# A change to a kernel

A Trainium2 kernel in raw Bass. Each change is traced through the code before it is run; then its result is given, and at the end why.

## The inputs

From the reference program:

~~~python
kernel_name = 'mk_prb_d1_jaxref_r4_a6d52a'
~~~

The reference program's inputs, by name, type and shape:

~~~text
L0_attn_x: float32 [1, 4096, 256]
L0_attn_Wq: float32 [256, 256]
L0_attn_bq: float32 [256]
L0_attn_Wk: float32 [256, 256]
L0_attn_bk: float32 [256]
L0_attn_Wv: float32 [256, 256]
L0_attn_bv: float32 [256]
L0_attn_Wo: float32 [256, 256]
L0_attn_bo: float32 [256]
L0_attn_gamma: float32 [256]
L0_attn_beta: float32 [256]
L0_attn_W1: float32 [256, 1024]
L0_attn_b1: float32 [1024]
L0_attn_W2: float32 [1024, 256]
L0_attn_b2: float32 [256]
L0_ffn_gate_w: float32 [8, 256]
L0_ffn_gate_b: float32 [8]
L0_ffn_up_w: float32 [8, 816, 256]
L0_ffn_up_b: float32 [8, 816]
L0_ffn_gp_w: float32 [8, 816, 256]
L0_ffn_gp_b: float32 [8, 816]
L0_ffn_down_w: float32 [8, 256, 816]
L0_ffn_down_b: float32 [8, 256]
~~~

## The kernel

This version passes the check below. Parts that the changes do not touch are left out, as marked.

~~~python
import concourse.bass as bass
from concourse import mybir
from collections import namedtuple
from contextlib import ExitStack
import numpy as np
F32, F32R = mybir.dt.float32, mybir.dt.float32r
I32, U32 = mybir.dt.int32, mybir.dt.uint32
ALU, ACT, AX = mybir.AluOpType, mybir.ActivationFunctionType, mybir.AxisListType
ds = bass.ds
P = 128
S, D, H, DH, WIN = 4096, 256, 8, 32, 64
KC = D // P
F1 = 4 * D
FC1 = F1 // P
E, F = 8, 816
NT = S // P
GT = 4
YB = 4
XB = 4
FILLS = 6
GN = GT * P
NG = S // GN
WT = GT + 1
WN = WT * P
PADROWS = S + 2 * WIN
BT = 2 * P
NB = (2 * S - E) // BT + E
SLOTS = NB * BT
REC = D + 2
FCH = 7
FR = F - (FCH - 1) * P
GRW = WIN + FR
GUC = 2 * KC * P
GUW = (FCH - 1) * GUC + KC * GRW
DWW = FCH * D
ROWS_AT = 4
DV = 4
GA = 3
BIW = 2 * FCH
EPS = 1e-5
SCALE = float(DH) ** -0.5
FAR = 1e30
C_ID, C_TRI, C_ONE, C_REV, C_TOK, C_BLK = 0, P, 2 * P, 3 * P, 3 * P + E, 3 * P + E + NT
C_EPS = C_BLK + NB
C_HOT = C_EPS + 1
C_W = C_HOT + 1
C_MID, C_LAST, C_FIRST = C_W, C_W + 2 * P, C_W + 4 * P
C_ALL = C_W + 6 * P
# ... lines 49 to 64 left out
V = [f"V{j}" for j in range(WT)]
LEAD = ["XT0", "XT1", "XT2", "Q0", "Q1", "K0", "K1", "K2", "K3"] + V
TURN = (["Y0", "O0", "XT0", "A0", "Y1", "O1", "XT1", "V0", "A1", "Y2", "O2", "XT2", "K0", "V1", "A2", "Q0", "Q1", "O3",
         "K1", "K2", "K3", "A3", "Y3", "V2", "V3", "V4", "X0", "X1"] + [f"F{c}" for c in range(FC1)])
FIRST = ["C", "BO"] + [u for u in TURN if u[0] != "Y"]
LAST = [u for u in TURN if u not in LEAD]
TAIL = [f"Y{j}" for j in range(GT)]
SEGMENTS = dict(lead=LEAD, first=FIRST, mid=TURN, last=LAST, tail=TAIL)
HI = ("X",)
assert all(len(uses) % 2 == 0 for uses in SEGMENTS.values())
Turn = namedtuple("Turn", "seg g f")
LEADING, OPENING, CLOSING, TRAILING = Turn("lead", 0, 0), Turn("first", 0, 0), Turn("last", NG - 1, NG - 2), Turn("tail", NG, NG - 1)
def uses_before(turn, count):
    lead, opening, middle = count(LEAD), count(FIRST), count(TURN)
    if turn.seg == "lead":
        return 0
    if turn.seg == "first":
        return lead
    if turn.seg == "tail":
        return lead + opening + (NG - 2) * middle + count(LAST)
    return turn.f * middle + lead + opening
def m_use(name, turn):
    n = SEGMENTS[turn.seg].index(name)
    return n % 2, uses_before(turn, lambda uses: len(uses) // 2) + n // 2
def hi_use(name, turn):
    def rounded(uses):
        return sum(u.startswith(HI) for u in uses)
    uses = SEGMENTS[turn.seg]
    return uses_before(turn, rounded) + rounded(uses[:uses.index(name)])
PAIRS = 4
def tile_at(turn, j):
    return 0 if turn.seg == "lead" else turn.g * GT + j
ROUTE_EXP, ROUTE_PICKS = 14, 15
ROUTE_SLOTS = 23
SMALL = 9
def program(nc, x, wq, wk, wv, wo, w1, w2, gate, rows, cols, gu_rec, dw_rec, bi_rec, const, out):
    xn_dram = nc.dram_tensor("xn_dram", (PADROWS, D), F32, kind="Internal").ap()
    xs_dram = nc.dram_tensor("xs_dram", (SLOTS, REC), F32, kind="Internal").ap()
    y_dram = nc.dram_tensor("y_dram", (2 * S, D), F32, kind="Internal").ap()
    with ExitStack() as ctx:
        def sems(names):
            return [ctx.enter_context(nc.semaphore(n)) for n in names.split()]
        def phase():
            stack = ExitStack()
            def tile(name, shape, dtype=F32):
                return stack.enter_context(nc.sbuf_tensor(name, [P, *shape] if isinstance(shape, list) else shape, dtype))
            return stack, tile
        bank = [ctx.enter_context(nc.psum_tensor(f"bank{i}", [P, 512], F32)) for i in range(8)]
# ... lines 113 to 174 left out
        xr = tile("xr", [2, 2, REC])
        raw_dw = tile("raw_dw", [2, DWW])
        bias = tile("bias", [2, BIW])
        assert 2 * GUW <= 3 * 2 * KC * D + WT * D + 2 * KC * WN
        gu_s = tile("gu_s", [2, 2, GUW], F32R)
        dw_s = tile("dw_s", [2, 2, DWW], F32R)
        ht = tile("ht", [2, 2, FCH, BT], F32R)
        xt_h, xt_l = (tile(n, [2, KC, BT], F32R) for n in ("xt_h", "xt_l"))
        gs, hf = (tile(n, [4, BT]) for n in ("gs", "hf"))
        ys = tile("ys", [2, 2, D])
        dest = tile("dest", [4], U32)
        wgt = tile("wgt", [2, 2])
        third.close()
        fourth, tile = phase()
        yg = tile("yg", [YB, 2, GT, D])
        fourth.close()
        const_loaded, small_loaded, zrec_ready, xs_filled, pads_filled = sems("const_loaded small_loaded zrec_ready xs_filled pads_filled")
        wraw_loaded = sems("wraw_loaded_0 wraw_loaded_1")
        wraw_hi, wraw_split = sems("wraw_hi wraw_split")
        xg_loaded = sems("xg_loaded_0 xg_loaded_1 xg_loaded_2 xg_loaded_3")
        xn_stored = sems("xn_stored_0 xn_stored_1")
        stats6, stats_ready, sd_ready, rstd_ready, xn_ready, xn_kept = sems("stats6 stats_ready sd_ready rstd_ready xn_ready xn_kept")
        xt_full, xt_copied, gate_full = sems("xt_full xt_copied gate_full")
        route, route_exp, slots_ready, counts_kept, starts_ready, slot_step = sems("route route_exp slots_ready counts_kept starts_ready slot_step")
        staged, = sems("staged")
        scattered = sems("scattered_0 scattered_1")
        win_loaded, xres_loaded = sems("win_loaded xres_loaded")
        m_full, m_free = sems("m_full_0 m_full_1"), sems("m_free_0 m_free_1")
        m_hi, = sems("m_hi")
        s_full, masked = sems("s_full masked")
        t_full, t_free = sems("t_full_0 t_full_1"), sems("t_free_0 t_free_1")
        nbq_ready, probs_ready, share_kept, share_ready = sems("nbq_ready probs_ready share_kept share_ready")
        pre_ready, ln6, ln_stats, ln_sd, ln_rstd, scaled, x2_ready, x2_half, x2_summed = sems(
            "pre_ready ln6 ln_stats ln_sd ln_rstd scaled x2_ready x2_half x2_summed")
        gelu_hi, gelu_split = sems("gelu_hi gelu_split")
        gu_loaded, dw_loaded, bi_loaded, xr_loaded = (sems(f"{n}_0 {n}_1") for n in ("gu_loaded", "dw_loaded", "bi_loaded", "xr_loaded"))
        gu_hi, gu_hi_act, gu_split, dw_hi, dw_split, dw_split_pool = sems("gu_hi gu_hi_act gu_split dw_hi dw_split dw_split_pool")
        ct_full, ct_hi, ct_split = sems("ct_full ct_hi ct_split")
        gu_full, gs_ready, z_ready, hf_ready, hhi_ready, h_split, pad_low, pad_high = sems("gu_full gs_ready z_ready hf_ready hhi_ready h_split pad_low pad_high")
        y_full, y_ready, y_kept = sems("y_full y_ready y_kept")
        y_sent = sems("y_sent_0 y_sent_1")
        yg_loaded = sems("yg_loaded_0 yg_loaded_1 yg_loaded_2 yg_loaded_3")
        sum_1, sum_2, out_stored = sems("sum_1 sum_2 out_stored")
        x_g = x.rearrange("(g t p) d -> g p t d", t=GT, p=P)
        out_g = out.rearrange("(g t p) d -> g p t d", t=GT, p=P)
        DENSE = [(wq, wq_s, KC, D), (wk, wk_s, KC, D), (wv, wv_s, KC, D), (w1, w1_s, KC, F1), (w2, w2_s, FC1, D)]
        passed = dict(zip((mybir.EngineType.SP, mybir.EngineType.Pool, mybir.EngineType.DVE), sems("passed_sp passed_pool passed_dve")))
        def one(ap):
            return ap.rearrange("p o d -> p (o d)")
        def spread(ap, shape):
            return ap.rearrange("p (n o) -> p n o", o=1).to_broadcast(shape)
        def across(ap, shape):
            return ap.rearrange("p (o n) -> p o n", o=1).to_broadcast(shape)
        def wait_first_done(eng):
            for stored in xn_stored:
                eng.wait_ge(stored, 16 * NG // 2)
            eng.wait_ge(xn_kept, NG)
            eng.wait_ge(gate_full, NG + 2)
            eng.wait_ge(wraw_split, len(DENSE))
        def wait_dense_done(eng):
            b, n = m_use("Y3", TRAILING)
            eng.wait_ge(m_free[b], n + 1)
            for k in range(2):
                eng.wait_ge(scattered[k], 16 * NT)
        def ring(c):
            return c % 3 if c < FCH - 1 else 3
        def before(b, c):
            n = FCH * b + (c - 2 if 3 <= c < FCH - 1 else c - 3 if c < 3 else 0)
            return None if isinstance(b, int) and n <= 0 else n
        def settle(eng):
            eng.sem_inc(passed[eng.engine])
        def through(b, p, n):
            return (b - p) * (n // 2) + n
        def blocks_of(eng, body):
            body(0, 0)
            body(1, 1)
            with eng.Fori(0, (NB - 3) // 2) as i:
                body(i * 2 + 2, 0)
                body(i * 2 + 3, 1)
            body(NB - 1, (NB - 1) % 2)
        def gu_cols(c):
            return slice(c * GUC, (c + 1) * GUC if c < FCH - 1 else GUW)
        def turns_of(eng, turn):
            turn(OPENING)
            with eng.Fori(0, NG - 2) as f:
                turn(Turn("mid", f + 1, f))
            turn(CLOSING)
        block = ctx.enter_context(nc.Block())
        @block.sync
        def _(sp):
# ... lines 265 to 275 left out
            sp.wait_ge(zrec_ready, 2)
            sp.dma_start(xn_dram[0:WIN, :], zrec[0:WIN, 0:D]).then_inc(pads_filled, 16)
            sp.dma_start(xn_dram[WIN + S:PADROWS, :], zrec[0:WIN, 0:D]).then_inc(pads_filled, 16)
            def store_xn(g):
                sp.wait_ge(xn_ready, g * GT + GT)
                sp.dma_start(xn_dram[g * GN + WIN:(g + 1) * GN + WIN, :].rearrange("(t p) d -> p t d", p=P), xg[:, g % XB]).then_inc(xn_stored[g % 2], 16)
            def load_again(g):
                sp.wait_ge(xn_stored[g % 2], 16 * (g // 2 + 1))
                sp.wait_ge(xn_kept, g + 1)
                sp.wait_ge(xt_full, g + 1)
                sp.dma_start(xg[:, g % XB], x_g[g + XB]).then_inc(xg_loaded[g % XB], 16)
            def fill(n):
                rows_at = n * (SLOTS // P // FILLS)
                sp.dma_start(xs_dram.rearrange("(n p) c -> p n c", p=P)[:, rows_at:rows_at + SLOTS // P // FILLS, :],
                             across(zrec[:, :], [P, SLOTS // P // FILLS, REC])).then_inc(xs_filled, 16)
            assert SLOTS // P % FILLS == 0
            def load_group(g):
                sp.dma_start(xwin[:, :, :], xn_dram[ds(g * GN, WN), :].rearrange("(t p) d -> p t d", p=P)).then_inc(win_loaded, 16)
            def load_residual(g):
                sp.dma_start(xres[:, :, :], x_g[ds(g, 1)].rearrange("o p t d -> p (o t) d")).then_inc(xres_loaded, 16)
# ... lines 296 to 309 left out
            sp.wait_ge(m_full[b], n + 1)
            settle(sp)
            load_group(1)
            def load_record(dst, records, b, loaded):
                e = sp.value_load(blk_e[0:1, ds(b, 1)], min_val=0, max_val=E - 1)
                new = sp.value_load(blk_e[0:1, ds(b + NB, 1)], min_val=0, max_val=1)
                sp.dma_start(dst, records[ds(e, 1)].rearrange("o p w -> p (o w)"), cond=new).then_inc(loaded, 16)
            def load_gu(b, p, wait=True):
                if wait:
                    sp.wait_ge(gu_split, (b - 1) * FCH)
                settle(sp)
                load_record(raw_gu[:, p], gu_rec, b, gu_loaded[p])
            def load_rows_of(b, p, wait=True):
                if wait:
                    sp.wait_ge(ct_full, b - 1)
                    settle(sp)
                    sp.wait_ge(y_kept, (b - 1) * 2)
                    settle(sp)
                sp.dma_start(xr[:, p], xs_dram[ds(b * BT, BT), :].rearrange("(t p) c -> p t c", p=P)).then_inc(xr_loaded[p], 16)
            def load_dw(b, p, wait=True):
                if wait:
                    sp.wait_ge(dw_split, (b - 1) * DV)
                    settle(sp)
                    sp.wait_ge(dw_split_pool, (b - 1) * (FCH - DV))
                settle(sp)
                load_record(raw_dw[:, p], dw_rec, b, dw_loaded[p])
            def load_bias(b, p, wait=True):
                if wait:
                    sp.wait_ge(z_ready, (b - 1) * FCH)
                settle(sp)
                load_record(bias[:, p], bi_rec, b, bi_loaded[p])
# ... lines 341 to 388 left out
            def load_rows(g, p):
                for k in range(2):
                    sp.dma_start(yg[:, p, k], y_dram[ds(g * GN + k * S, GN), :].rearrange("(t p) d -> p t d", p=P)).then_inc(yg_loaded[p], 16)
            def store_out(g):
                sp.wait_ge(sum_2, g + 1)
                settle(sp)
                sp.dma_start(out_g[ds(g, 1)].rearrange("o p t d -> p (o t) d"), xn[:, ds(g * GT, GT), :]).then_inc(out_stored, 16)
            for g in range(YB):
# ... lines 397 to 403 left out
            sp.wait_ge(out_stored, 16 * NG)
        @block.gpsimd
        def _(pool):
            def load_dense(n):
                src, _, chunks, width = DENSE[n]
                if n >= 2:
                    pool.wait_ge(wraw_split, n - 1)
                pool.dma_start(wraw[:, n % 2, 0:chunks * width].rearrange("p (c n) -> p c n", c=chunks),
                               src.rearrange("(c p) n -> p c n", p=P)).then_inc(wraw_loaded[n % 2], 16)
            load_dense(0)
            nc.gpsimd.memset(zrec[:, :], 0.0).then_inc(zrec_ready, 1)
            pool.wait_ge(zrec_ready, 1)
            nc.gpsimd.iota(zrec[:, D:D + 1].bitcast(I32), [[0, 1]], base=2 * S, channel_multiplier=1).then_inc(zrec_ready, 1)
            for n, (_, dst, chunks, width) in enumerate(DENSE):
                if n + 1 < len(DENSE):
# ... lines 419 to 421 left out
                hi, lo = (dst[:, part].rearrange("p c n -> p (c n)") for part in range(2))
                nc.gpsimd.tensor_copy(hi, w).then_inc(wraw_hi, 1)
                pool.wait_ge(wraw_hi, n + 1)
                nc.gpsimd.tensor_tensor(lo, w, hi.bitcast(F32), ALU.subtract).then_inc(wraw_split, 1)
            done = [0]
            def follow(ins):
                done[0] += 1
                ins.then_inc(slot_step, 1)
                pool.wait_ge(slot_step, done[0])
# ... lines 431 to 433 left out
            for n in range(5):
                dst, ahead = other[n % 2], 1 << n
                follow(nc.gpsimd.tensor_tensor(dst[:, ahead:NT, :], src[:, ahead:NT, :], src[:, 0:NT - ahead, :], ALU.add))
                follow(nc.gpsimd.tensor_copy(dst[:, 0:ahead, :], src[:, 0:ahead, :]))
                src = dst
            follow(nc.gpsimd.tensor_tensor(rt[11][:, :, :], src[:, :, :], rt[5][:, :, :], ALU.subtract))
            follow(nc.gpsimd.tensor_tensor(rt[11][:, :, :], rt[11][:, :, :], rt[3][:, :, :], ALU.add))
            pool.wait_ge(starts_ready, 1)
            follow(nc.gpsimd.tensor_tensor(rt[11][:, :, :], rt[11][:, :, :], across(r8[4][:, :], big), ALU.add))
            for k, sel in enumerate((rt[2], rt[6])):
                follow(nc.gpsimd.tensor_tensor(fold[:, :, :], rt[11][:, :, :], sel[:, :, :], ALU.mult))
                for width in (4, 2, 1):
                    follow(nc.gpsimd.tensor_tensor(fold[:, :, 0:width], fold[:, :, 0:width], fold[:, :, width:2 * width], ALU.add))
                follow(nc.gpsimd.tensor_copy(slot[:, k, :], fold[:, :, 0]))
            assert done[0] == ROUTE_SLOTS
            def scatter(g):
                for j in range(GT):
                    t = g * GT + j
                    for k in range(2):
                        nc.gpsimd.tensor_copy(stage[:, k, 0:D], one(xn[:, ds(t, 1), :])).then_inc(staged, 1)
                        nc.gpsimd.tensor_copy(stage[:, k, D:REC], one(meta[:, k, ds(t, 1), :])).then_inc(staged, 1)
                        nc.gpsimd.tensor_copy(sidx[:, k:k + 1], slot[:, k, ds(t, 1)]).then_inc(staged, 1)
                        pool.wait_ge(staged, t * 6 + (3 * k + 3))
                        settle(pool)
                        nc.gpsimd.indirect_dma_start(xs_dram, bass.IndirectOffsetOnAxis(sidx[:, k:k + 1], 0), stage[:, k, :], None).then_inc(scattered[k], 16)
                    for k in range(2):
                        pool.wait_ge(scattered[k], t * 16 + 16)
                    settle(pool)
            def residual(g):
                pool.wait_ge(xres_loaded, g * 16 + 16)
                for j in range(GT):
                    pool.wait_ge(x2_ready, g * GT + (j + 1))
                    nc.gpsimd.tensor_tensor(xres[:, j, :], xres[:, j, :], x2[:, j, :], ALU.add).then_inc(x2_half, 1)
                    pool.wait_ge(x2_half, g * GT + (j + 1))
                    nc.gpsimd.tensor_tensor(xres[:, j, :], xres[:, j, :], b2_b, ALU.add).then_inc(x2_summed, 1)
            pool.wait_ge(small_loaded, 16 * SMALL)
            pool.wait_ge(xs_filled, 16 * FILLS)
            pool.wait_ge(slots_ready, 1)
            pool.wait_ge(xn_kept, NG)
            with pool.Fori(0, NG) as g:
                scatter(g)
                residual(g)
            wait_dense_done(pool)
            for p in range(2):
                nc.gpsimd.memset(ht[:, p, 1, FCH - 1, :].bitcast(F32), 0.0).then_inc(pad_low, 1)
            pool.wait_ge(pad_low, 2)
            def keep_meta(b, p):
                pool.wait_ge(xr_loaded[p], through(b, p, 16))
                if not isinstance(b, int) or b >= 2:
                    pool.wait_ge(y_sent[p], (b - p) * 16)
                    pool.wait_ge(y_ready, b - 1)
                settle(pool)
                nc.gpsimd.tensor_copy(dest[:, 2 * p:2 * p + 2], xr[:, p, :, D].bitcast(U32)).then_inc(y_kept, 1)
                nc.gpsimd.tensor_copy(wgt[:, p, :], xr[:, p, :, D + 1]).then_inc(y_kept, 1)
            def dw_low(b, p, c):
                cs = slice(c * D, (c + 1) * D)
                if c == DV:
                    pool.wait_ge(dw_hi, b * 2 + 2)
                nc.gpsimd.tensor_tensor(dw_s[:, p, 1, cs], raw_dw[:, p, cs], dw_s[:, p, 0, cs].bitcast(F32), ALU.subtract).then_inc(dw_split_pool, 1)
            def h_low(b, p, c):
                m = P if c < FCH - 1 else FR
                pool.wait_ge(hhi_ready, b * FCH + (c + 1))
                nc.gpsimd.tensor_tensor(ht[0:m, p, 1, c, :], hf[0:m, ring(c), :], ht[0:m, p, 0, c, :].bitcast(F32), ALU.subtract).then_inc(h_split, 1)
            def send(b, p):
                pool.wait_ge(y_ready, b + 1)
                settle(pool)
                for t in range(2):
                    index = dest[:, 2 * p + t:2 * p + t + 1]
                    nc.gpsimd.indirect_dma_start(y_dram, bass.IndirectOffsetOnAxis(index, 0), ys[:, p, t, :], None,
                                                 bounds_check=2 * S - 1, oob_is_err=False).then_inc(y_sent[p], 16)
            def body(b, p):
                for c in range(FCH):
                    h_low(b, p, c)
                    if c == 2:
                        keep_meta(b, p)
                for c in range(DV, FCH):
                    dw_low(b, p, c)
                if not isinstance(b, int) or b >= 1:
                    send(b - 1, 1 - p)
            blocks_of(pool, body)
            send(NB - 1, (NB - 1) % 2)
        @block.scalar
        def _(act):
            def sqrt_group(g, par):
                act.wait_ge(stats_ready, g * GT + GT)
                nc.scalar.activation(sd[:, par], mv[:, par, :, 1], ACT.Sqrt, bias=eps).then_inc(sd_ready, 1)
            def copy_group(g, par):
                act.wait_ge(xn_ready, g * GT + GT)
                nc.scalar.activation(xn[:, ds(g * GT, GT), :], xg[:, par], ACT.Copy).then_inc(xn_kept, 1)
                act.wait_ge(xt_full, g + 1)
                act.wait_ge(gate_full, g + 1)
                for k in range(KC):
                    nc.scalar.activation(xt[:, par % 2, k, :], bank[2 * (par % 2) + k][:, :], ACT.Copy).then_inc(xt_copied, 1)
            act.sem_inc(xt_copied, 4)
            act.wait_ge(const_loaded, 16)
# ... lines 529 to 534 left out
            def full(name, at):
                b, n = m_use(name, at)
                act.wait_ge(m_full[b], n + 1)
                return m_bank[b]
            def window_hi(at, n):
                w = BT if n < 2 else P
                bk = full(f"XT{n}", at)
                nc.scalar.activation(xw_h[:, :, n * BT:n * BT + w], bk[:, :].rearrange("p (k c) -> p k c", k=KC)[:, :, 0:w], ACT.Copy).then_inc(m_hi, 1)
            def q_copy(at, c):
                b, _ = m_use(f"Q{c}", at)
                bk = full(f"Q{c}", at)
                nc.scalar.activation(q[:, c, :], bk[:, :], ACT.Identity, bias=nbq[:, c:c + 1], scale=-SCALE).then_inc(m_free[b], 1)
            def v_copy(at, j):
                b, n = m_use(f"V{j}", at)
                bk = full(f"V{j}", at)
                nc.scalar.activation(v[:, j, :, :], bk[:, 0:D].rearrange("p (h d) -> p h d", d=DH), ACT.Copy).then_inc(m_free[b], 1)
            def probs(at, j, r):
                n = tile_at(at, j)
                act.wait_ge(masked, n * H + (2 * r + 2))
                for c in range(KC):
                    h = r + 4 * c
                    nc.scalar.activation(sm[:, j % 2, h, :], sm[:, j % 2, h, :], ACT.Exp, bias=least[:, j % 2, c, r:r + 1], scale=-1.0,
                                         accum_out=total[:, j % 2, c, r:r + 1]).then_inc(probs_ready, 1)
            def pt_copy(g, j, r):
                n = g * GT + j
                act.wait_ge(t_full[r % 2], n * 3 + 2 if r == 2 else n * 2 + (r // 2 + 1))
                nc.scalar.activation(pt[:, r].rearrange("p a n -> p (a n)"), t_bank[r % 2][:, :], ACT.Copy).then_inc(t_free[r % 2], 1)
            def shares_copy(g, j):
                n = g * GT + j
                act.wait_ge(t_full[0], n * 3 + 3)
                nc.scalar.activation(shares[:, j % 2, :], t_bank[0][:, 0:D], ACT.Copy).then_inc(t_free[0], 1)
            def x2_hi(at):
                for n in range(2):
                    bk = full(f"X{n}", at)
                    nc.scalar.activation(x2t_h[:, :, n * BT:(n + 1) * BT], bk[:, :].rearrange("p (k c) -> p k c", k=KC), ACT.Copy).then_inc(m_hi, 1)
            def gelu(at):
                for c in range(FC1):
                    bk = full(f"F{c}", at)
                    b, n = m_use(f"F{c}", at)
                    if c >= 2:
                        act.wait_ge(gelu_split, at.g * FC1 + (c - 1))
                    nc.scalar.activation(h1[:, c % 2, :], bk[:, :], ACT.Gelu, bias=col[:, 4 + c:5 + c]).then_inc(m_free[b], 1)
                    act.wait_ge(m_free[b], n + 1)
                    nc.scalar.activation(h_h[:, c, :], h1[:, c % 2, :], ACT.Copy).then_inc(gelu_hi, 1)
# ... lines 579 to 628 left out
            def rows_hi(b, p):
                act.wait_ge(ct_full, b + 1)
                nc.scalar.activation(xt_h[:, p], bank[4][:, :].rearrange("p (k c) -> p k c", k=KC), ACT.Copy).then_inc(ct_hi, 1)
            def gate_bias(b, p, c):
                act.wait_ge(gu_full, b * FCH + (c + 1))
                if c < FCH - 1:
                    nc.scalar.activation(gs[:, ring(c), :], bank[ring(c)][:, 0:BT], ACT.Identity, bias=bias[:, p, c:c + 1]).then_inc(gs_ready, 1)
                else:
                    nc.scalar.activation(gs[WIN:WIN + FR, 3, :], bank[3][0:FR, 0:BT], ACT.Identity, bias=bias[0:FR, p, c:c + 1]).then_inc(gs_ready, 1)
            def silu(b, p, c):
                m = P if c < FCH - 1 else FR
                act.wait_ge(z_ready, b * FCH + (c + 1))
                nc.scalar.activation(hf[0:m, ring(c), :], hf[0:m, ring(c), :], ACT.Silu).then_inc(hf_ready, 1)
                if c == 0 and (not isinstance(b, int) or b >= 2):
                    act.wait_ge(y_full, b - 1)
                act.wait_ge(hf_ready, b * FCH + (c + 1))
                nc.scalar.activation(ht[0:m, p, 0, c, :], hf[0:m, ring(c), :], ACT.Copy).then_inc(hhi_ready, 1)
            def gu_high(b, p, c):
                if c == FCH - GA:
                    act.wait_ge(gu_loaded[p], through(b, p, 16))
                    if not isinstance(b, int) or b >= 2:
                        act.wait_ge(gu_full, (b - 1) * FCH)
                nc.scalar.activation(gu_s[:, p, 0, gu_cols(c)], raw_gu[:, p, gu_cols(c)], ACT.Copy).then_inc(gu_hi_act, 1)
            def dw_high(b, p):
                act.wait_ge(dw_loaded[p], through(b, p, 16))
                if not isinstance(b, int) or b >= 2:
                    act.wait_ge(y_full, b - 1)
                for cs in (slice(0, DV * D), slice(DV * D, DWW)):
                    nc.scalar.activation(dw_s[:, p, 0, cs], raw_dw[:, p, cs], ACT.Copy).then_inc(dw_hi, 1)
            def body(b, p):
                act.wait_ge(bi_loaded[p], through(b, p, 16))
                more = not isinstance(b, int) or b < NB - 1
                for c in range(FCH + 1):
                    if c < FCH:
                        gate_bias(b, p, c)
                    if c >= 1:
                        silu(b, p, c - 1)
                    if c == ROWS_AT and more:
                        rows_hi(b + 1, 1 - p)
                if more:
                    for c in range(FCH - GA, FCH):
                        gu_high(b + 1, 1 - p, c)
                dw_high(b, p)
            act.wait_ge(pad_high, 2)
            rows_hi(0, 0)
            for c in range(FCH - GA, FCH):
# ... lines 675 to 677 left out
        def _(dve):
            dve.wait_ge(const_loaded, 16)
            def statistics(g, i, par):
                dve.wait_ge(xg_loaded[par], i * 16 + 16)
                for t in range(GT):
                    nc.vector.bn_stats(st6[:, par % 2, t, :], xg[:, par, t, :]).then_inc(stats6, 1)
                dve.wait_ge(stats6, g * GT + GT)
                settle(dve)
                for t in range(GT):
                    nc.vector.bn_aggr(mv[:, par % 2, t, :], st6[:, par % 2, t, :]).then_inc(stats_ready, 1)
            def standardise(g, par):
                dve.wait_ge(stats_ready, g * GT + GT)
                dve.wait_ge(sd_ready, g + 1)
                nc.vector.reciprocal(rstd[:, par % 2], sd[:, par % 2]).then_inc(rstd_ready, 1)
                dve.wait_ge(rstd_ready, g + 1)
                for t in range(GT):
                    nc.vector.tensor_scalar(xg[:, par, t, :], xg[:, par, t, :], mv[:, par % 2, t, 0:1], rstd[:, par % 2, t:t + 1],
                                            ALU.subtract, ALU.mult).then_inc(xn_ready, 1)
            with dve.Fori(0, NG // XB) as i:
                statistics(i * XB, i, 0)
# ... lines 698 to 702 left out
            def link(ins):
                steps[0] += 1
                ins.then_inc(route, 1)
                dve.wait_ge(route, steps[0])
# ... lines 707 to 712 left out
            def pick(values, top, sel, scratch, index):
                link(nc.vector.tensor_reduce(top[:, :], values[:, :, :], AX.X, ALU.max))
                link(nc.vector.tensor_tensor(scratch[:, :, :], values[:, :, :], spread(top[:, :], big), ALU.is_equal))
                link(nc.vector.tensor_tensor(scratch[:, :, :], scratch[:, :, :], rev, ALU.mult))
                link(nc.vector.tensor_reduce(index[:, :], scratch[:, :, :], AX.X, ALU.max))
                link(nc.vector.tensor_tensor(sel[:, :, :], spread(index[:, :], big), rev, ALU.is_equal))
            def route_first():
                pick(logits, r1[0], one1, rt[1], r1[1])
            def route_second():
                link(nc.vector.scalar_tensor_tensor(rt[3][:, :, :], one1[:, :, :], -3e38, logits[:, :, :], ALU.mult, ALU.add))
                pick(rt[3], r1[2], one2, rt[4], r1[3])
                link(nc.vector.tensor_tensor(rt[7][:, :, :], logits[:, :, :], spread(r1[0][:, :], big), ALU.subtract))
                link(nc.vector.tensor_tensor(r1[5][:, :], r1[2][:, :], r1[0][:, :], ALU.subtract))
                assert steps[0] == ROUTE_EXP
                link(nc.vector.tensor_tensor(rt[9][:, :, :], one1[:, :, :], one2[:, :, :], ALU.add))
                assert steps[0] == ROUTE_PICKS
# ... lines 729 to 738 left out
            def route_starts(at):
# ... lines 740 to 751 left out
                for n in range(3):
# ... lines 753 to 755 left out
                    src = dst
                nc.vector.tensor_tensor(r8[4][:, :], r8[3][:, :], r8[0][:, :], ALU.subtract).then_inc(starts_ready, 1)
            def route_blocks():
                wide = [P, NB, E]
                link(nc.vector.tensor_tensor(rb[:, :, :], spread(cst[:, C_BLK:C_BLK + NB], wide), across(r8[3][:, :], wide), ALU.is_ge))
                link(nc.vector.tensor_reduce(rbs[:, :], rb[:, :, :], AX.X, ALU.add))
                link(nc.vector.tensor_scalar(rbs[0:1, :], rbs[0:1, :], float(E - 1), None, ALU.min))
                link(nc.vector.tensor_copy(new[0:1, :], cst[0:1, C_ONE:C_ONE + NB]))
                link(nc.vector.tensor_tensor(new[0:1, 2:NB], rbs[0:1, 2:NB], rbs[0:1, 0:NB - 2], ALU.not_equal))
                link(nc.vector.tensor_copy(blk_e[0:1, NB:2 * NB], new[0:1, :]))
                nc.vector.tensor_copy(blk_e[0:1, 0:NB], rbs[0:1, :]).then_inc(slots_ready, 1)
            def full(name, at):
                b, n = m_use(name, at)
                dve.wait_ge(m_full[b], n + 1)
                if name.startswith(HI):
                    dve.wait_ge(m_hi, hi_use(name, at) + 1)
                return m_bank[b], m_free[b]
            def window_lo(at, n):
                w = BT if n < 2 else P
                bk, free = full(f"XT{n}", at)
                cs = slice(n * BT, n * BT + w)
                nc.vector.tensor_tensor(xw_l[:, :, cs], bk[:, :].rearrange("p (k c) -> p k c", k=KC)[:, :, 0:w], xw_h[:, :, cs].bitcast(F32), ALU.subtract).then_inc(free, 1)
            def k_copy(at, n):
                c, half = n // 2, n % 2
                bk, free = full(f"K{n}", at)
                nc.vector.tensor_scalar(k[:, c, half * WN // 2:(half + 1) * WN // 2], bk[:, 0:WN // 2], col[:, 2 + c:3 + c], None, ALU.add).then_inc(free, 1)
            def add_bv(at):
                bk, free = full("BO", at)
                nc.vector.tensor_tensor(bo_b, bk[:, 0:D], bo_b, ALU.add).then_inc(free, 1)
            def masked_min(at, j, pairs, mask):
                dve.wait_ge(s_full, tile_at(at, j) + 1)
                settle(dve)
                for r in pairs:
                    for c in range(KC):
                        h = r + 4 * c
                        nc.vector.tensor_tensor_reduce(out=sm[:, j % 2, h, :], in0=s_bank[r][:, c * 2 * P:(c + 1) * 2 * P], in1=mask, scale=1.0,
                                                       scalar=3e38, op0=ALU.add, op1=ALU.min, accum_out=least[:, j % 2, c, r:r + 1]).then_inc(masked, 1)
            def share_of(at, j):
                n = tile_at(at, j)
                dve.wait_ge(probs_ready, n * H + H)
                nc.vector.reciprocal(share[:, j % 2], total[:, j % 2]).then_inc(share_kept, 1)
                dve.wait_ge(share_kept, n + 1)
                nc.vector.tensor_copy(wide_share[:, j % 2, :].rearrange("p (h d) -> p h d", d=DH),
                                      spread(share[:, j % 2].rearrange("p c r -> p (c r)"), [P, H, DH])).then_inc(share_ready, 1)
            def pt_copy(g, j):
                dve.wait_ge(t_full[0], (g * GT + j) * 3 + 1)
                nc.vector.tensor_copy(pt[:, 0].rearrange("p a n -> p (a n)"), t_bank[0][:, :]).then_inc(t_free[0], 1)
            def normalise(at, j):
                n = at.g * GT + j
                bk, free = full(f"O{j}", at)
                dve.wait_ge(t_free[0], n * 3 + 4)
                nc.vector.tensor_tensor(ot[:, :, :].rearrange("p k n -> p (k n)"), bk[:, 0:D], shares[:, j % 2, :], ALU.mult).then_inc(free, 1)
            def add_attention(at, j):
                bk, free = full(f"A{j}", at)
                nc.vector.tensor_tensor(x2[:, j, :], bk[:, 0:D], one(xn[:, ds(at.g * GT + j, 1), :]), ALU.add).then_inc(free, 1)
            def attention_stats(at, j):
# ... lines 812 to 820 left out
                dve.wait_ge(ln_stats, n)
                nc.vector.scalar_tensor_tensor(x2[:, j, :], x2[:, j, :], mv2[:, j, 0:1], gam_b, ALU.subtract, ALU.mult).then_inc(scaled, 1)
            def layernorm_scale(g):
                dve.wait_ge(ln_sd, g + 1)
                nc.vector.reciprocal(rs2[:, :], sd2[:, :]).then_inc(ln_rstd, 1)
                dve.wait_ge(ln_rstd, g + 1)
                dve.wait_ge(scaled, g * GT + GT)
            def layernorm(g, j):
                nc.vector.scalar_tensor_tensor(x2[:, j, :], x2[:, j, :], rs2[:, j:j + 1], bet_b, ALU.mult, ALU.add).then_inc(x2_ready, 1)
            def x2_lo(at, n):
                bk, free = full(f"X{n}", at)
                cs = slice(n * BT, (n + 1) * BT)
                nc.vector.tensor_tensor(x2t_l[:, :, cs], bk[:, :].rearrange("p (k c) -> p k c", k=KC), x2t_h[:, :, cs].bitcast(F32), ALU.subtract).then_inc(free, 1)
            def gelu_lo(g):
                for c in range(FC1):
                    dve.wait_ge(gelu_hi, g * FC1 + (c + 1))
                    nc.vector.tensor_tensor(h_l[:, c, :], h1[:, c % 2, :], h_h[:, c, :].bitcast(F32), ALU.subtract).then_inc(gelu_split, 1)
            def dense_sum(at, j):
                if j == 0:
                    for k in range(2):
                        dve.wait_ge(scattered[k], at.f * (16 * GT) + 16 * GT)
                dve.wait_ge(x2_summed, at.f * GT + (j + 1))
                bk, free = full(f"Y{j}", at)
                nc.vector.tensor_tensor(one(xn[:, ds(at.f * GT + j, 1), :]), bk[:, 0:D], xres[:, j, :], ALU.add).then_inc(free, 1)
# ... lines 845 to 913 left out
            for p in range(2):
                nc.vector.tensor_copy(ht[:, p, 0, FCH - 1, :], cst[:, C_HOT:C_HOT + 1].to_broadcast([P, BT])).then_inc(pad_high, 1)
            def gu_high(b, p, c):
                if c == 0:
                    dve.wait_ge(gu_loaded[p], through(b, p, 16))
                    if not isinstance(b, int) or b >= 2:
                        dve.wait_ge(gu_full, (b - 1) * FCH)
                nc.vector.tensor_copy(gu_s[:, p, 0, gu_cols(c)], raw_gu[:, p, gu_cols(c)]).then_inc(gu_hi, 1)
            def gu_low(b, p, c):
                if c < FCH - GA:
                    dve.wait_ge(gu_hi, b * (FCH - GA) + (c + 1))
                else:
                    dve.wait_ge(gu_hi_act, b * GA + (c + 1 - (FCH - GA)))
                nc.vector.tensor_tensor(gu_s[:, p, 1, gu_cols(c)], raw_gu[:, p, gu_cols(c)], gu_s[:, p, 0, gu_cols(c)].bitcast(F32), ALU.subtract).then_inc(gu_split, 1)
            def dw_low(b, p):
                dve.wait_ge(dw_hi, b * 2 + 1)
                cs = slice(0, DV * D)
                nc.vector.tensor_tensor(dw_s[:, p, 1, cs], raw_dw[:, p, cs], dw_s[:, p, 0, cs].bitcast(F32), ALU.subtract).then_inc(dw_split, DV)
            def up_times_gate(b, p, c):
                dve.wait_ge(gs_ready, b * FCH + (c + 1))
                n = before(b, c)
                if n is not None:
                    dve.wait_ge(h_split, n)
                if c < FCH - 1:
                    nc.vector.scalar_tensor_tensor(hf[:, ring(c), :], bank[ring(c)][:, BT:2 * BT], bias[:, p, FCH + c:FCH + c + 1], gs[:, ring(c), :],
                                                   ALU.add, ALU.mult).then_inc(z_ready, 1)
                else:
                    nc.vector.scalar_tensor_tensor(hf[0:FR, 3, :], bank[3][WIN:WIN + FR, 0:BT], bias[WIN:WIN + FR, p, FCH + c:FCH + c + 1], gs[WIN:WIN + FR, 3, :],
                                                   ALU.add, ALU.mult).then_inc(z_ready, 1)
            def rows_lo(b, p):
                dve.wait_ge(ct_hi, b + 1)
                nc.vector.tensor_tensor(xt_l[:, p], bank[4][:, :].rearrange("p (k c) -> p k c", k=KC), xt_h[:, p].bitcast(F32), ALU.subtract).then_inc(ct_split, 1)
            def weigh(b, p):
                dve.wait_ge(y_full, b + 1)
                dve.wait_ge(y_kept, b * 2 + 2)
                if not isinstance(b, int) or b >= 2:
                    dve.wait_ge(y_sent[p], (b - p) * 16)
                for t in range(2):
                    ins = nc.vector.tensor_scalar(ys[:, p, t, :], bank[5 + p][:, t * D:(t + 1) * D], wgt[:, p, t:t + 1], None, ALU.mult)
                ins.then_inc(y_ready, 1)
            def body(b, p):
                dve.wait_ge(bi_loaded[p], through(b, p, 16))
                more = not isinstance(b, int) or b < NB - 1
                for c in range(FCH):
                    if more and c < FCH - GA:
                        gu_high(b + 1, 1 - p, c)
                    up_times_gate(b, p, c)
                    if more and c < FCH - GA:
                        gu_low(b + 1, 1 - p, c)
                    if more and c == ROWS_AT:
                        rows_lo(b + 1, 1 - p)
                if more:
                    for c in range(FCH - GA, FCH):
                        gu_low(b + 1, 1 - p, c)
                dw_low(b, p)
                if not isinstance(b, int) or b >= 1:
                    weigh(b - 1, 1 - p)
# ... lines 971 to 978 left out
            def add_rows(g, p, n):
                dve.wait_ge(yg_loaded[p], n * 32 + 32)
                span = xn[:, ds(g * GT, GT), :]
                nc.vector.tensor_tensor(span, span, yg[:, p, 0], ALU.add).then_inc(sum_1, 1)
                dve.wait_ge(sum_1, g + 1)
                nc.vector.tensor_tensor(span, span, yg[:, p, 1], ALU.add).then_inc(sum_2, 1)
# ... lines 985 to 988 left out
        def _(pe):
            def passes(dst, lhs, rhs, start, stop):
                nc.tensor.matmul(dst, lhs[0], rhs[0], start=start, stop=False)
                nc.tensor.matmul(dst, lhs[0], rhs[1], start=False, stop=False)
                return nc.tensor.matmul(dst, lhs[1], rhs[0], start=False, stop=stop)
# ... lines 994 to 996 left out
            def turn_group(g, par):
                pe.wait_ge(xn_ready, g * GT + GT)
                pe.wait_ge(xt_copied, g * 2 + 2)
                for k in range(KC):
                    for t in range(GT):
                        ins = nc.tensor.transpose(bank[2 * (par % 2) + k][:, t * P:(t + 1) * P], xg[:, par, t, k * P:(k + 1) * P], ident)
                ins.then_inc(xt_full, 1)
            def gate_group(g, par):
                pe.wait_ge(xt_copied, g * 2 + 6)
                for t in range(GT):
                    for k in range(KC):
                        ins = nc.tensor.matmul(bank[4][:, ds(g * (GT * E) + t * E, E)], xt[:, par % 2, k, t * P:(t + 1) * P], gate_s[:, k, :],
                                               start=(k == 0), stop=(k == KC - 1))
                ins.then_inc(gate_full, 1)
# ... lines 1011 to 1016 left out
            def take(name, at, after=()):
                b, n = m_use(name, at)
                for other in after:
                    bo, no = m_use(other, at)
                    if bo != b:
                        pe.wait_ge(m_free[bo], no + 1)
                if not isinstance(n, int) or n > 0:
                    pe.wait_ge(m_free[b], n)
                return m_bank[b], m_full[b]
            every = slice(None)
            def parts(w, k, cs):
                return [w[:, part, k, cs] for part in range(2)]
            def pair(h, l, *index):
                return [h[index], l[index]]
            def window(at, n):
                bk, full = take(f"XT{n}", at)
                for j in range(2 * n, min(2 * n + 2, WT)):
                    for k in range(KC):
                        ins = nc.tensor.transpose(bk[:, k * BT + (j % 2) * P:k * BT + (j % 2) * P + P], xwin[:, j, k * P:(k + 1) * P], ident)
                ins.then_inc(full, 1)
            def query(at, c):
                bk, full = take(f"Q{c}", at, ("XT2",) if c == 0 else ("XT1",))
                for k in range(KC):
                    ins = passes(bk[:, :], parts(wq_s, k, slice(c * P, (c + 1) * P)), pair(xw_h, xw_l, every, k, slice(WIN, WIN + GN)), k == 0, k == KC - 1)
                ins.then_inc(full, 1)
            def keys(at, n):
                c, half = n // 2, n % 2
                bk, full = take(f"K{n}", at)
                for k in range(KC):
                    ins = passes(bk[:, 0:WN // 2], parts(wk_s, k, slice(c * P, (c + 1) * P)),
                                 pair(xw_h, xw_l, every, k, slice(half * WN // 2, (half + 1) * WN // 2)), k == 0, k == KC - 1)
                ins.then_inc(full, 1)
            def values(at, j):
                bk, full = take(f"V{j}", at)
                for k in range(KC):
                    ins = passes(bk[:, 0:D], pair(xw_h, xw_l, every, k, slice(j * P, (j + 1) * P)), parts(wv_s, k, every), k == 0, k == KC - 1)
                ins.then_inc(full, 1)
# ... lines 1054 to 1063 left out
            def turn_probs(at, j, r):
                n = at.g * GT + j
                pe.wait_ge(probs_ready, n * H + (2 * r + 2))
                pe.wait_ge(t_free[r % 2], n * 2 + (r // 2 + 1) if r % 2 else n * 3 + (r // 2 + 1))
                for c in range(KC):
                    for kb in range(2):
                        ins = nc.tensor.transpose(t_bank[r % 2][:, (2 * c + kb) * P:(2 * c + kb + 1) * P], sm[:, j % 2, r + 4 * c, kb * P:(kb + 1) * P], ident)
                ins.then_inc(t_full[r % 2], 1)
            def turn_shares(at, j):
                n = at.g * GT + j
                pe.wait_ge(share_ready, n + 1)
                pe.wait_ge(t_free[0], n * 3 + 3)
                for c in range(KC):
                    ins = nc.tensor.transpose(t_bank[0][:, c * P:(c + 1) * P], wide_share[:, j % 2, c * P:(c + 1) * P], ident)
                ins.then_inc(t_full[0], 1)
# ... lines 1079 to 1089 left out
            def out_project(at, j):
                bk, full = take(f"A{j}", at, (f"O{j}",))
                for k in range(KC):
                    ins = nc.tensor.matmul(bk[:, 0:D], ot[:, k, :], wo_s[:, k, :], start=(k == 0), stop=(k == KC - 1))
                ins.then_inc(full, 1)
            def turn_x2(at, n):
                bk, full = take(f"X{n}", at)
                for j in range(2 * n, 2 * n + 2):
                    pe.wait_ge(x2_ready, at.g * GT + (j + 1))
                    for k in range(KC):
                        ins = nc.tensor.transpose(bk[:, k * BT + (j % 2) * P:k * BT + (j % 2) * P + P], x2[:, j, k * P:(k + 1) * P], ident)
                ins.then_inc(full, 1)
# ... lines 1102 to 1127 left out
            def counts(at):
                bk, full = take("C", at)
                pe.wait_ge(route, ROUTE_PICKS)
                for n, ones in enumerate((C_TRI, C_ONE)):
                    ins = nc.tensor.matmul(bk[:, n * NT * E:(n + 1) * NT * E], cst[:, ones:ones + P], rt[9][:, :, :].rearrange("p t e -> p (t e)"), start=True, stop=True)
                ins.then_inc(full, 1)
            def project_bv(at):
                bk, full = take("BO", at)
                for k in range(KC):
                    bv = col[:, 2 * KC + FC1 + k:2 * KC + FC1 + k + 1].to_broadcast([P, P])
                    ins = nc.tensor.matmul(bk[:, 0:D], bv, wo_s[:, k, :], start=(k == 0), stop=(k == KC - 1))
                ins.then_inc(full, 1)
# ... lines 1140 to 1160 left out
                def fill(j, *chunks):
                    if at.seg != "first":
                        narrow(at, j, chunks)
# ... lines 1164 to 1223 left out
            def turn_rows(b, p):
                pe.wait_ge(xr_loaded[p], through(b, p, 16))
                pe.wait_ge(ct_split, b)
                for k in range(KC):
                    for t in range(2):
                        ins = nc.tensor.transpose(bank[4][:, k * BT + t * P:k * BT + (t + 1) * P], xr[:, p, t, k * P:(k + 1) * P], ident)
                ins.then_inc(ct_full, 1)
            def gate_up(b, p):
                pe.wait_ge(ct_split, b + 1)
                for c in range(FCH):
                    pe.wait_ge(gu_split, b * FCH + (c + 1))
                    n = before(b, c)
                    if n is not None:
                        pe.wait_ge(z_ready, n)
                    w = P if c < FCH - 1 else GRW
                    for part in range(2 if c < FCH - 1 else 1):
                        for k in range(KC):
                            o = c * GUC + (k * 2 * P + part * P if c < FCH - 1 else k * GRW)
                            ins = passes(bank[ring(c)][0:w, part * BT:(part + 1) * BT], [gu_s[:, p, i, o:o + w] for i in range(2)],
                                         [xt_h[:, p, k, :], xt_l[:, p, k, :]], k == 0, k == KC - 1)
                    ins.then_inc(gu_full, 1)
                    if c == ROWS_AT - 1 and (not isinstance(b, int) or b < NB - 1):
                        turn_rows(b + 1, 1 - p)
            def down(b, p):
                pe.wait_ge(dw_split, b * DV + DV)
                pe.wait_ge(dw_split_pool, b * (FCH - DV) + (FCH - DV))
                pe.wait_ge(h_split, b * FCH + FCH)
                if not isinstance(b, int) or b >= 2:
                    pe.wait_ge(y_ready, b - 1)
                for t in range(2):
                    for c in range(FCH):
                        ins = passes(bank[5 + p][:, t * D:(t + 1) * D], [ht[:, p, i, c, t * P:(t + 1) * P] for i in range(2)],
                                     [dw_s[:, p, i, c * D:(c + 1) * D] for i in range(2)], c == 0, c == FCH - 1)
                ins.then_inc(y_full, 1)
            def body(b, p):
                gate_up(b, p)
                if not isinstance(b, int) or b >= 1:
                    down(b - 1, 1 - p)
            turn_rows(0, 0)
            blocks_of(pe, body)
            down(NB - 1, (NB - 1) % 2)
def kernel(**inputs):
    import concourse.bacc as bacc
    from concourse.bass_utils import run_bass_kernel_spmd
    a = {n: np.ascontiguousarray(v) for n, v in inputs.items()}
    def attn(n):
        return a["L0_attn_" + n]
    rows = np.zeros((5, D), np.float32)
    for n, name in enumerate(("bo", "gamma", "beta", "b2")):
        rows[n] = attn(name)
    rows[4, 0:E] = a["L0_ffn_gate_b"]
    cols = np.concatenate([attn("bq").reshape(KC, P).T, attn("bk").reshape(KC, P).T, attn("b1").reshape(FC1, P).T, attn("bv").reshape(KC, P).T], axis=1)
    gate = a["L0_ffn_gate_w"].T.reshape(KC, P, E).transpose(1, 0, 2)
    gate_t = a["L0_ffn_gp_w"].transpose(0, 2, 1).reshape(E, KC, P, F)
    up_t = a["L0_ffn_up_w"].transpose(0, 2, 1).reshape(E, KC, P, F)
    gu = np.zeros((E, P, GUW), np.float32)
    for c in range(FCH):
        for k in range(KC):
            if c < FCH - 1:
                o = c * GUC + k * 2 * P
                gu[:, :, o:o + P] = gate_t[:, k, :, c * P:(c + 1) * P]
                gu[:, :, o + P:o + 2 * P] = up_t[:, k, :, c * P:(c + 1) * P]
            else:
                o = c * GUC + k * GRW
                gu[:, :, o:o + FR] = gate_t[:, k, :, c * P:F]
                gu[:, :, o + WIN:o + WIN + FR] = up_t[:, k, :, c * P:F]
    down = np.zeros((E, FCH * P, D), np.float32)
    down[:, 0:F] = a["L0_ffn_down_w"].transpose(0, 2, 1)
    down[:, F] = a["L0_ffn_down_b"]
    down = down.reshape(E, FCH, P, D).transpose(0, 2, 1, 3).reshape(E, P, DWW)
    bi = np.zeros((E, P, BIW), np.float32)
    for n, (name, last) in enumerate((("gp_b", 0), ("up_b", WIN))):
        v = a["L0_ffn_" + name]
        bi[:, :, n * FCH:n * FCH + FCH - 1] = v[:, 0:(FCH - 1) * P].reshape(E, FCH - 1, P).transpose(0, 2, 1)
        bi[:, last:last + FR, n * FCH + FCH - 1] = v[:, (FCH - 1) * P:F]
    named = [("x", attn("x").reshape(S, D)), ("wq", attn("Wq")), ("wk", attn("Wk")), ("wv", attn("Wv")), ("wo", attn("Wo")), ("w1", attn("W1")), ("w2", attn("W2")),
             ("gate", gate), ("rows", rows), ("cols", cols), ("gu", gu), ("dw", down), ("bi", bi), ("const", constants())]
    nc = bacc.Bacc("TRN2", target_bir_lowering=False, num_devices=1)
    arrays, args = {}, []
    for name, v in named:
        v = np.ascontiguousarray(v)
        arrays[f"in_{name}_dram"] = v
        args.append(nc.dram_tensor(f"in_{name}_dram", v.shape, mybir.dt.from_np(v.dtype), kind="ExternalInput").ap())
    args.append(nc.dram_tensor("out_0_dram", (S, D), F32, kind="ExternalOutput").ap())
    program(nc, *args)
    r = run_bass_kernel_spmd(nc, [arrays], core_ids=[0])
    return r.results[0]["out_0_dram"].reshape(1, S, D)
~~~

## The check

Each version is built for the chip and then run in the instruction-level simulator with its race detector on. The run must end, and the outputs must be finite and agree with the reference within bounds. A version can fail by a data race, a semaphore race, a deadlock, NaN or inf, wrong values, a read of memory that it has not written, or a refusal by the build. The simulator fills memory that was never written with NaN and refuses most reads of bytes that still belong to an earlier tile.

## Change 1, to the kernel above

~~~diff
--- before.py
+++ after.py
@@ -210,7 +210,7 @@
         gu_loaded, dw_loaded, bi_loaded, xr_loaded = (sems(f"{n}_0 {n}_1") for n in ("gu_loaded", "dw_loaded", "bi_loaded", "xr_loaded"))
         gu_hi, gu_hi_act, gu_split, dw_hi, dw_split, dw_split_pool = sems("gu_hi gu_hi_act gu_split dw_hi dw_split dw_split_pool")
         ct_full, ct_hi, ct_split = sems("ct_full ct_hi ct_split")
-        gu_full, gs_ready, z_ready, hf_ready, hhi_ready, h_split, pad_low, pad_high = sems("gu_full gs_ready z_ready hf_ready hhi_ready h_split pad_low pad_high")
+        gu_full, gs_ready, z_ready, hf_ready, hhi_ready, h_split, pad_high = sems("gu_full gs_ready z_ready hf_ready hhi_ready h_split pad_high")
         y_full, y_ready, y_kept = sems("y_full y_ready y_kept")
         y_sent = sems("y_sent_0 y_sent_1")
         yg_loaded = sems("yg_loaded_0 yg_loaded_1 yg_loaded_2 yg_loaded_3")
@@ -474,9 +474,6 @@
                 scatter(g)
                 residual(g)
             wait_dense_done(pool)
-            for p in range(2):
-                nc.gpsimd.memset(ht[:, p, 1, FCH - 1, :].bitcast(F32), 0.0).then_inc(pad_low, 1)
-            pool.wait_ge(pad_low, 2)
             def keep_meta(b, p):
                 pool.wait_ge(xr_loaded[p], through(b, p, 16))
                 if not isinstance(b, int) or b >= 2:
@@ -492,8 +489,14 @@
                 nc.gpsimd.tensor_tensor(dw_s[:, p, 1, cs], raw_dw[:, p, cs], dw_s[:, p, 0, cs].bitcast(F32), ALU.subtract).then_inc(dw_split_pool, 1)
             def h_low(b, p, c):
                 m = P if c < FCH - 1 else FR
+                if c == FCH - 1:
+                    pool.wait_ge(h_split, b * FCH + c)
+                    settle(pool)
                 pool.wait_ge(hhi_ready, b * FCH + (c + 1))
-                nc.gpsimd.tensor_tensor(ht[0:m, p, 1, c, :], hf[0:m, ring(c), :], ht[0:m, p, 0, c, :].bitcast(F32), ALU.subtract).then_inc(h_split, 1)
+                low = ht[0:m, p, 1, c, :] if c < FCH - 1 else ht[WIN:WIN + m, p, 0, c, :]
+                nc.gpsimd.tensor_tensor(low, hf[0:m, ring(c), :], ht[0:m, p, 0, c, :].bitcast(F32), ALU.subtract).then_inc(h_split, 1)
+                if c == FCH - 1:
+                    pool.wait_ge(h_split, b * FCH + FCH)
             def send(b, p):
                 pool.wait_ge(y_ready, b + 1)
                 settle(pool)
@@ -1251,9 +1254,12 @@
                 if not isinstance(b, int) or b >= 2:
                     pe.wait_ge(y_ready, b - 1)
                 for t in range(2):
-                    for c in range(FCH):
-                        ins = passes(bank[5 + p][:, t * D:(t + 1) * D], [ht[:, p, i, c, t * P:(t + 1) * P] for i in range(2)],
-                                     [dw_s[:, p, i, c * D:(c + 1) * D] for i in range(2)], c == 0, c == FCH - 1)
+                    for c in range(FCH - 1):
+                        passes(bank[5 + p][:, t * D:(t + 1) * D], [ht[:, p, i, c, t * P:(t + 1) * P] for i in range(2)],
+                               [dw_s[:, p, i, c * D:(c + 1) * D] for i in range(2)], c == 0, False)
+                    for i in range(2):
+                        ins = nc.tensor.matmul(bank[5 + p][:, t * D:(t + 1) * D], ht[:, p, 0, FCH - 1, t * P:(t + 1) * P],
+                                               dw_s[:, p, i, DWW - D:DWW], start=False, stop=i == 1)
                 ins.then_inc(y_full, 1)
             def body(b, p):
                 gate_up(b, p)
@@ -1290,6 +1296,7 @@
     down = np.zeros((E, FCH * P, D), np.float32)
     down[:, 0:F] = a["L0_ffn_down_w"].transpose(0, 2, 1)
     down[:, F] = a["L0_ffn_down_b"]
+    down[:, F - FR + WIN:F + WIN] = down[:, F - FR:F]
     down = down.reshape(E, FCH, P, D).transpose(0, 2, 1, 3).reshape(E, P, DWW)
     bi = np.zeros((E, P, BIW), np.float32)
     for n, (name, last) in enumerate((("gp_b", 0), ("up_b", WIN))):
~~~

### Trace

1. Hunks, in order.
 - Semaphores: `pad_low` leaves the name list and the string.
 - Pool, after `wait_dense_done(pool)`: two memsets of `ht[:, p, 1, FCH - 1, :]` and the wait `pad_low >= 2` go.
 - Pool `h_low`: for c = 6, a wait on `h_split`, a settle, a new destination `ht[WIN:WIN + m, p, 0, c, :]`, and a wait on `h_split` afterwards.
 - PE `down`: `passes` runs for c = 0..5. Chunk 6 becomes two matmuls with stationary `ht[:, p, 0, 6]` and moving `dw_s[:, p, i, DWW - D:DWW]`, into bank 5 + p.
 - Host: rows of `down` are duplicated before the reshape.

2. Constants. FR = 816 - 6*128 = 48, WIN = 64, FCH = 7, D = 256, DWW = 1792. The new destination is partitions 64:112 of chunk 6. The moving slice is 1536:1792, exactly chunk 6. The two new sequences each have one count to check: 7 names against 7 quoted semaphore words (`gu_full` through `pad_high`), which agree.

3. Host rows. `down[:, F - FR + WIN:F + WIN]` is 832:880, and the source 768:816 is 48 rows as well, with no overlap. The array has 7*128 = 896 rows. Row 816 holds the bias and lies outside 832:880, so it survives. In chunk 6 this gives rows 0:48 weights, 48 bias, 49:64 zero, 64:112 weights again, 112:128 zero.

4. Does the arithmetic still match? Before, chunk 6 summed hi·Whi + hi·Wlo + lo·Whi, plus bias through the hot row. Now the stationary operand holds hi in 0:48, the hot value in 48 and lo in 64:112. Part 0 gives hi·Whi + bhi + lo·Whi; part 1 gives hi·Wlo + blo + lo·Wlo. The only extra term is lo·Wlo, which moves the sum nearer to the exact product. `dw_s` part 1 is produced for whole partitions in `dw_low`, with c = 6 on Pool, so rows 64:112 have both parts. DVE does c = 0..3 and Pool 4..6, covering all seven.

5. Are all 128 partitions of `ht[:, p, 0, 6]` written before PE reads them? DVE writes them all with `nc.vector.tensor_copy(ht[:, p, 0, FCH - 1, :], cst[:, C_HOT:C_HOT + 1]...)`. ACT then overwrites 0:48, and Pool 64:112. `constants` is left out, so the exact C_HOT column cannot be read. Row 48 had to carry 1 in the passing code for the bias. Any finite value in 49:64 or 112:128 meets zero weights, and 64:112 is overwritten in every block. The result therefore does not depend on the unseen rows of that column.

6. Removed memset: which reader of `ht[:, p, 1, 6]` remains? `passes` now stops at c = 5 and the two new matmuls index 0. Pool's old write there is redirected too. Nothing printed reads those bytes. The removed wait `pad_low >= 2` protected only Pool's own memset against its later writes. `wait_dense_done(pool)` stays in front of the first `h_low`, so tiles reused from the dense phase are still guarded on Pool.

7. Could the Pool write race with DVE's initial fill of partitions 64:112? It now writes a region DVE wrote. ACT executes `act.wait_ge(pad_high, 2)` before the body, and its chunk 6 copy raises `hhi_ready` to 7 in block 0. Pool executes `pool.wait_ge(hhi_ready, b * FCH + (c + 1))`, i.e. 7, before writing. That chain orders fill, ACT copy and Pool write.

8. Could it overtake PE's read two blocks earlier? In block 2, p = 0, ht[.., 0] was last read by `down(0, 0)`. ACT's `silu` at c = 0 waits `y_full >= b - 1` = 1, attached to the last matmul of `down(0, 0)`; matmuls complete in program order per the Trainium skill's TensorE page. ACT's copy for c = 6 follows and raises `hhi_ready` to 21, and Pool waits for 21. A middle block b = 10 waits `y_full >= 9`, which counts `down(8)`. For the last block, b = NB - 1, the same formula covers `down(NB - 3)`. No open pair here. In blocks 0 and 1 no PE read precedes.

9. Forward direction: PE waits `h_split >= b * FCH + FCH`, i.e. 7 in block 0 and 14 in block 1. The low write of chunk 6 carries that seventh increment, so PE sees rows 64:112. ACT's write to 0:48 precedes it through `hhi_ready`.

10. Pool's shifted operation: inputs start at partition 0, output at 64. Pool's consecutive instructions are no barrier between cores, as the Trainium skill's GPSIMD page states, and here output partitions belong to other cores than the inputs. Could one core's share conflict with a neighbour instruction? Before it stands `pool.wait_ge(h_split, b * FCH + c)`: values 6, 13, 20, all earlier h_low operations finished. After it stands `pool.wait_ge(h_split, b * FCH + FCH)`: 7, 14, 21. The next Pool work, `dw_low`, touches dw_s and raw_dw only. `keep_meta` at c = 2 touches dest and wgt, unrelated bytes.

11. Can those waits hang or be met ambiguously? Only Pool increments `h_split`, by one each, seven per block. Before c = 6 of block b exactly 7b + 6 have been issued, and after it 7b + 7. Both targets come from earlier instructions on the same queue, none of which needs the waiting instruction. DVE's `before(b, 6)` waits 7b, the previous block complete, so hf ring 3 stays safe too. The added stall reaches no cyclic dependency.

12. Operand legality. Both SBUF inputs start at partition 0; the output starts at 64 and spans 48, up to 112. GpSimd touches no PSUM. Free shape is [48, 256] for all three: `ht[.., c, :]` is BT = 256 wide and `hf[0:m, 3, :]` too. The output remains F32R. The Trainium skill does not say that GpSimd's output start must equal its input start, and its remark about native 16 partitions leaves this the least supported point; no printed line performs the same shift on Pool, though ACT and DVE shift 0 to 64 and back in chunk 6.

13. Matmul flags. For t = 0: c = 0, k-pass one has start True, all others False, and the final i = 1 has stop True. For t = 1 the start comes after t = 0 has finished accumulating, in disjoint columns of the same bank, so clearing bits there loses nothing. Stationary is [128, 128], moving [128, 256], output [128, 256]: shapes agree. `ins` is assigned inside the i loop and the final one of t = 1 carries `y_full`.

14. Weighing. No fault was found in values, coverage, ordering or counts. The riskiest new access is Pool's write to `ht[64:112, p, 0, 6]`, closed by the `hhi_ready` wait behind ACT's `y_full` and `pad_high` waits, with the `h_split` waits around it for the cores. The residual doubt is a refusal of the partition shift on GpSimd. The forecast is that the version passes.

Verdict before the run: it passes the check (chance of passing: 84 in 100).

### Result

The version passed the check.

## Why change 1 passed

A near version failed with a data race:

~~~text
RaceCondition: Serialization hazard (Pool instruction with Q7 core 4 writing SBUF partitions 64-79 then Pool instruction with Q7 core 0 writing SBUF partitions 64-79): the earlier instruction is Pool instruction #373 and engine Pool is only synchronized with Pool instructions through #368 when the current instruction issues; two Q7 cores both reading, or both writing, the same 16 SBUF partitions at the same time can corrupt data and hang the Pool engine (seen on trn2 hardware). Make the Pool engine wait for the earlier instruction's completion before it issues the current one.
Earlier instruction:
[cut]
~~~

From that version to this one:

~~~diff
--- before.py
+++ after.py
@@ -490,7 +490,12 @@
             def h_low(b, p, c):
                 m = P if c < FCH - 1 else FR
+                if c == FCH - 1:
+                    pool.wait_ge(h_split, b * FCH + c)
+                    settle(pool)
                 pool.wait_ge(hhi_ready, b * FCH + (c + 1))
                 low = ht[0:m, p, 1, c, :] if c < FCH - 1 else ht[WIN:WIN + m, p, 0, c, :]
                 nc.gpsimd.tensor_tensor(low, hf[0:m, ring(c), :], ht[0:m, p, 0, c, :].bitcast(F32), ALU.subtract).then_inc(h_split, 1)
+                if c == FCH - 1:
+                    pool.wait_ge(h_split, b * FCH + FCH)
             def send(b, p):
                 pool.wait_ge(y_ready, b + 1)
~~~

The weakest place is the shifted Pool write `ht[WIN:WIN + m, p, 0, c, :]`. The settled rule is that the Q7 cores of a Pool compute instruction are counted from the operand's start partition. Its 48 output partitions therefore go to cores 0, 1 and 2, and core 0 writes 64-79. In an ordinary start-0, 128-partition write, core 4 writes 64-79. The message adds that two cores both reading, or both writing, the same 16 partitions at once is a hazard; it speaks of partitions and does not ask for the same bytes.

The near version lacked both `h_split` waits. Its run reports core 4, then core 0, writing 64-79, with Pool synchronized only through #368 while the earlier instruction is #373. The message does not say which line #373 is; likely it is an earlier full-height `h_low` write, such as c = 5.

`pool.wait_ge(h_split, b * FCH + c)` makes all six earlier `h_low` operations of the block complete (6, 13, 20 for b = 0, 1, 2). The wait for `b * FCH + FCH` holds back the next full-height write, `dw_low` at c = 4. That reverse pair, core 0 then core 4, is not run. `hhi_ready` tracks ACT's copy, so it does not show that Pool's previous write is complete.

On a chip. No chip run of this version is shown, and a pass in the simulator leaves that open.

The trace in hindsight. The forecast was right. Step 10 decided it, with the right two waits but a partly wrong reason.

Step 10, "output partitions belong to other cores than the inputs": false. Cores 0 to 2 read 0-47 and write 64-111. The conflict is with neighbouring start-0 writes.

Step 10, "touches dw_s and raw_dw only", used as clearance: `dw_low` writes partitions 64-79 with core 4, and different bytes do not clear it. The trailing wait does. The same holds for "unrelated bytes", said of `keep_meta`: its full-height copies are cleared by the two waits, not by their addresses.

The result settles step 12's doubt about the shifted output, and that no left-out line uses `pad_low`. Step 5 leans on the left-out `constants`.

To carry over. When a Pool compute instruction gets an operand with a shifted start partition, recount its Q7 cores from that start. Then check for a completion wait both before and after it against neighbouring Pool instructions that write the same 16-partition groups (or, where the shifted operand is an input, read them), even in other tiles.
